# Second LayerNorm normalisation moved from the Vector engine to the Scalar engine, with new Pool statistics and reordered Sync, Scalar and Vector schedules

A Trainium2 kernel in raw Bass, reviewed for correctness before it was run.

## The reference

~~~python
import numpy as np
import jax
import jax.numpy as jnp
def _softmax(x, axis=-1):
    return jax.nn.softmax(x, axis=axis)
def _gelu(x):
    return jax.nn.gelu(x, approximate=True)
def _silu(x):
    return jax.nn.silu(x)
def _sigmoid(x):
    return jax.nn.sigmoid(x)
def _layernorm(x, axis=-1, eps=1e-05):
    m = jnp.mean(x, axis=axis, keepdims=True)
    v = jnp.var(x, axis=axis, keepdims=True)
    return (x - m) / jnp.sqrt(v + eps)
def _scatter_add(tgt, idx, src, axis=0):
    return tgt.at[idx].add(src)
def _segment_sum(src, seg, n):
    return jax.ops.segment_sum(src, seg, n)
kernel_name = 'mk_xattn_ffn_d1_seqx_r2_90cb10'
def setup_inputs(seed: int=0):
    np.random.seed(seed)
    _w = jnp.asarray
    def _rec_inputs():
        import jax
        import jax.numpy as jnp
        _rk = jax.random.key(seed)
        x = 7.22e-05 + 1 * jax.random.normal(jax.random.fold_in(_rk, 1), (2, 2048, 512), jnp.float32)
        _lenS = 2048 - jax.random.randint(jax.random.fold_in(_rk, 7), (2,), 0, max(1, 2048 // 4) + 1, jnp.int32)
        _lenS2 = 77 - jax.random.randint(jax.random.fold_in(_rk, 8), (2,), 0, max(1, 77 // 4) + 1, jnp.int32)
        _ctx_1024P = jax.random.normal(jax.random.fold_in(_rk, 11), (2, 16, 512), jnp.float32)
        _ctx_1024c = jax.random.dirichlet(jax.random.fold_in(_rk, 511), 0.3 * jnp.ones((16,), jnp.float32), (2, 77))
        _ctx_1024t = jnp.einsum('bsk,bkd->bsd', _ctx_1024c, _ctx_1024P)
        _ctx_1024t = _ctx_1024t * jax.lax.rsqrt(jnp.mean(jnp.square(_ctx_1024t)) + 1e-12) * 0.953939
        ctx_1024 = 2.81802e-05 + 1.00001 * (_ctx_1024t + 0.3 * jax.random.normal(jax.random.fold_in(_rk, 611), (2, 77, 512), jnp.float32))
        _validS = jnp.arange(2048)[None, :] < _lenS[:, None]
        _validS2 = jnp.arange(77)[None, :] < _lenS2[:, None]
        _causal = jnp.tril(jnp.ones((2048, 2048), dtype=bool))
        mask_BxS2_bk0 = jnp.logical_not(jnp.broadcast_to(_validS2[:, :], (2, 77)))
        return (x, ctx_1024, mask_BxS2_bk0)
    x, ctx_1024, mask_BxS2_bk0 = _rec_inputs()
    def _L0_xattn_setup():
        import jax, jax.numpy as jnp
        import numpy as np
        B, LQ, LKV = (8, 512, 1024)
        QDIM, KDIM, HID = (512, 512, 512)
        key = jax.random.key(seed)
        ks = jax.random.split(key, 12)
        s = lambda d: 1.0 / np.sqrt(d)
        return {'query': jax.random.normal(ks[0], (B, LQ, QDIM), jnp.float32), 'key_value': jax.random.normal(ks[1], (B, LKV, KDIM), jnp.float32), 'key_mask': jax.random.randint(ks[2], (B, LKV), 0, 2).astype(bool), 'Wq': jax.random.uniform(ks[3], (QDIM, HID), jnp.float32, -s(QDIM), s(QDIM)), 'bq': jax.random.uniform(ks[4], (HID,), jnp.float32, -s(QDIM), s(QDIM)), 'Wk': jax.random.uniform(ks[5], (KDIM, HID), jnp.float32, -s(KDIM), s(KDIM)), 'bk': jax.random.uniform(ks[6], (HID,), jnp.float32, -s(KDIM), s(KDIM)), 'Wv': jax.random.uniform(ks[7], (KDIM, HID), jnp.float32, -s(KDIM), s(KDIM)), 'bv': jax.random.uniform(ks[8], (HID,), jnp.float32, -s(KDIM), s(KDIM)), 'Wo': jax.random.uniform(ks[9], (HID, QDIM), jnp.float32, -s(HID), s(HID)), 'bo': jax.random.uniform(ks[10], (QDIM,), jnp.float32, -s(HID), s(HID))}
    _L0_xattn_all = _L0_xattn_setup()
    _L0_xattn_in = {k: v for k, v in _L0_xattn_all.items() if k in ('Wq', 'bq', 'Wk', 'bk', 'Wv', 'bv', 'Wo', 'bo')}
    del _L0_xattn_all
    def _L0_ffn_setup():
        import jax, jax.numpy as jnp
        import numpy as np
        INPUT_SIZE = 512
        OUTPUT_SIZE = 512
        key = jax.random.key(seed)
        kx, kt, kp, ktn, kpn = jax.random.split(key, 5)
        x = jax.random.normal(kx, (8, 1024, INPUT_SIZE), dtype=jnp.float32)
        theta = jax.random.normal(kt, (INPUT_SIZE, OUTPUT_SIZE), dtype=jnp.float32) * 0.02
        phi = jax.random.normal(kp, (INPUT_SIZE, OUTPUT_SIZE), dtype=jnp.float32) * 0.02
        theta_noise = jax.random.normal(ktn, (INPUT_SIZE, OUTPUT_SIZE), dtype=jnp.float32) * 0.01
        phi_noise = jax.random.normal(kpn, (INPUT_SIZE, OUTPUT_SIZE), dtype=jnp.float32) * 0.01
        return {'x': x, 'theta': theta, 'phi': phi, 'theta_noise': theta_noise, 'phi_noise': phi_noise}
    _L0_ffn_all = _L0_ffn_setup()
    _L0_ffn_in = {k: v for k, v in _L0_ffn_all.items() if k in ('theta', 'phi', 'theta_noise', 'phi_noise')}
    del _L0_ffn_all
    return {'x': x, 'ctx_1024': ctx_1024, 'mask_BxS2_bk0': mask_BxS2_bk0, 'L0_xattn_Wq': _L0_xattn_in['Wq'], 'L0_xattn_bq': _L0_xattn_in['bq'], 'L0_xattn_Wk': _L0_xattn_in['Wk'], 'L0_xattn_bk': _L0_xattn_in['bk'], 'L0_xattn_Wv': _L0_xattn_in['Wv'], 'L0_xattn_bv': _L0_xattn_in['bv'], 'L0_xattn_Wo': _L0_xattn_in['Wo'], 'L0_xattn_bo': _L0_xattn_in['bo'], 'L0_ffn_theta': _L0_ffn_in['theta'], 'L0_ffn_phi': _L0_ffn_in['phi'], 'L0_ffn_theta_noise': _L0_ffn_in['theta_noise'], 'L0_ffn_phi_noise': _L0_ffn_in['phi_noise']}
def reference(x, ctx_1024, mask_BxS2_bk0, L0_xattn_Wq, L0_xattn_bq, L0_xattn_Wk, L0_xattn_bk, L0_xattn_Wv, L0_xattn_bv, L0_xattn_Wo, L0_xattn_bo, L0_ffn_theta, L0_ffn_phi, L0_ffn_theta_noise, L0_ffn_phi_noise):
    import jax
    import jax.numpy as jnp
    def _L0_xattn_ref(query, key_value, key_mask, Wq, bq, Wk, bk, Wv, bv, Wo, bo):
        import jax, jax.numpy as jnp
        import numpy as np
        B, LQ, LKV = (8, 512, 1024)
        QDIM, KDIM, HID = (512, 512, 512)
        Q = query @ Wq + bq
        K = key_value @ Wk + bk
        V = key_value @ Wv + bv
        hid = Q.shape[-1]
        scores = jnp.einsum('bqh,bkh->bqk', Q, K) / jnp.sqrt(jnp.float32(hid))
        scores = jnp.where(key_mask[:, None, :], scores, jnp.float32(-1000000000.0))
        attn = jax.nn.softmax(scores, axis=-1)
        context = jnp.einsum('bqk,bkh->bqh', attn, V)
        return context @ Wo + bo
    def _L0_ffn_ref(x, theta, phi, theta_noise, phi_noise):
        import jax, jax.numpy as jnp
        import numpy as np
        INPUT_SIZE = 512
        OUTPUT_SIZE = 512
        real = jnp.einsum('bti,io->bto', x, jnp.cos(theta + theta_noise))
        imag = jnp.einsum('bti,io->bto', x, jnp.sin(phi + phi_noise))
        return jnp.sqrt(real * real + imag * imag)
    x = x + _L0_xattn_ref(_layernorm(x, axis=-1), ctx_1024, mask_BxS2_bk0, L0_xattn_Wq, L0_xattn_bq, L0_xattn_Wk, L0_xattn_bk, L0_xattn_Wv, L0_xattn_bv, L0_xattn_Wo, L0_xattn_bo)
    x = x + _L0_ffn_ref(_layernorm(x, axis=-1), L0_ffn_theta, L0_ffn_phi, L0_ffn_theta_noise, L0_ffn_phi_noise)
    return x
_drawn_inputs = setup_inputs
def setup_inputs(seed=0):
    import zlib
    import numpy as np
    out = dict(_drawn_inputs(seed))
    spreads = {}
    factors = {'L0_xattn_bq': 45.396,
     'L0_xattn_bk': 64.0,
     'L0_xattn_bv': 3.979,
     'L0_ffn_theta': 8.0,
     'L0_ffn_theta_noise': 8.0}
    for name, (base, spread) in spreads.items():
        noise = np.random.default_rng([zlib.crc32(name.encode()), seed]).standard_normal(out[name].shape)
        drawn = base * np.exp(spread * noise) if base else spread * noise
        out[name] = jnp.asarray(drawn.astype(out[name].dtype))
    for name, factor in factors.items():
        out[name] = (out[name] * factor).astype(out[name].dtype)
    return out
~~~

## The kernel before

This version passed the check below.

Parts that the change does not touch are left out, as marked.

~~~python
import math
from contextlib import ExitStack
import numpy as np
import concourse.bass as bass
from concourse import mybir
F32 = mybir.dt.float32
F16 = mybir.dt.float16
U8 = mybir.dt.uint8
ALU = mybir.AluOpType
ACT = mybir.ActivationFunctionType
AX = mybir.AxisListType
P = 128
BATCH, SEQ, DIM, KEYS = 2, 2048, 512, 77
HID = DIM
CH = DIM // P
TILES = 4
ROWS = TILES * P
GROUPS = BATCH * SEQ // ROWS
BLOCKS = GROUPS // BATCH
HALF = CH * DIM // 2
KK = BATCH * KEYS
LN_EPS = 1e-5
MASKED = 1e9
SM_SCALE = 1.0 / math.sqrt(HID)
H_SCALE = 256.0
W_SCALE = 4096.0
UNSCALE = 1.0 / (H_SCALE * W_SCALE)
P_SCALE = 4096.0
V_SCALE = 8192.0
TINY = 1e-30
STACK = 3 * KEYS
REST = STACK - P
ROUND = 1.5 * 2.0 ** 23
TURN_HI = 6.28125
TURN_LO = 2.0 * math.pi - TURN_HI
SIN_MAX = 3.1415925
def build(nc, x, xT, ctxT, mask, Wk, WqT, Wv, Wo, bq, bk, bv, bo, theta, theta_noise, phi, phi_noise, out):
    with ExitStack() as ctx:
        def sb(name, shape, dt=F32):
            return ctx.enter_context(nc.sbuf_tensor(name, shape, dt))
        def bank(name):
            return ctx.enter_context(nc.psum_tensor(name, [P, DIM], F32))
        def sem(name):
            return ctx.enter_context(nc.semaphore(name))
# ... lines 45 to 70 left out
        w_lo = [sb(f"w_lo{i}", [P, CH, DIM], F16) for i in range(2)]
        vw_scaled = sb("vw_scaled", [KEYS, BATCH, DIM])
        vw_lo = sb("vw_lo", [KEYS, BATCH, DIM], F16)
        vw_stack = [sb(f"vw_stack{i}", [P, BATCH, DIM], F16) for i in range(2)]
        ones_row = sb("ones_row", [1, P])
        key_max = sb("key_max", [KEYS, 1])
        vw_max = sb("vw_max", [1, 1])
        vw_max_all = sb("vw_max_all", [P, 1])
        vw_max_inv = sb("vw_max_inv", [P, 1])
        vw_scale = sb("vw_scale", [P, 1])
        total_scale = sb("total_scale", [P, 1])
        ident = sb("ident", [P, P])
        minus_half = sb("minus_half", [P, TILES])
        eps = sb("eps", [P, TILES])
        xb = [sb(f"xb{i}", [P, TILES, DIM]) for i in range(2)]
        xTb = sb("xTb", [P, CH, ROWS])
        stats1 = sb("stats1", [P, TILES, 6])
        mv1 = sb("mv1", [P, TILES, 2])
        veps1 = sb("veps1", [P, TILES])
        rstd1 = sb("rstd1", [P, TILES])
        logits = sb("logits", [P, TILES, KEYS])
        shifted = sb("shifted", [P, TILES, KEYS])
        top = sb("top", [P, TILES])
        probs = sb("probs", [P, TILES, KEYS])
        total = sb("total", [P, TILES])
        inv_total = sb("inv_total", [P, TILES])
        probsT = sb("probsT", [KEYS, ROWS])
        p_split = sb("p_split", [P, TILES, 2 * P], F16)
        pT = sb("pT", [P, 2 * TILES, P], F16)
        scaled_total = sb("scaled_total", [P, TILES])
        x2 = [sb(f"x2_{i}", [P, TILES, DIM]) for i in range(2)]
        stats2 = sb("stats2", [P, TILES, 6])
        mv2 = sb("mv2", [P, TILES, 2])
        veps2 = sb("veps2", [P, TILES])
        rstd2 = sb("rstd2", [P, TILES])
        h = [sb(f"h{i}", [P, DIM]) for i in range(2)]
        h_split = [sb(f"h_split{j}", [P, 2, DIM], F16) for j in range(TILES)]
        hT = [sb(f"hT{j}", [P, 2, CH, P], F16) for j in range(TILES)]
        sq_re = [sb(f"sq_re{i}", [P, DIM]) for i in range(2)]
        sq_im = [sb(f"sq_im{i}", [P, DIM]) for i in range(2)]
        power = wk
        result = wv
        re_bank = [bank("re0"), bank("re1")]
        im_bank = [bank("im0"), bank("im1")]
        score_bank = bank("score_bank")
        pT_bank = bank("pT_bank")
        att_bank = [bank("att0"), bank("att1")]
        prep = [re_bank[0], re_bank[1], im_bank[0], im_bank[1], score_bank, pT_bank, att_bank[0], att_bank[1]]
        ld_ctx, ld_wk, ld_wq, ld_wv, ld_wo = (sem(f"ld_{n}") for n in ("ctx", "wk", "wq", "wv", "wo"))
        ld_bq, ld_bk, ld_bv, ld_bo, ld_mask = (sem(f"ld_{n}") for n in ("bq", "bk", "bv", "bo", "mask"))
# ... lines 121 to 136 left out
        angle_step = sem("angle_step")
        angle_ready = sem("angle_ready")
        sine_made = sem("sine_made")
        w_hi_ready, w_ready = sem("w_hi_ready"), sem("w_ready")
        x_loaded = [sem("x_loaded0"), sem("x_loaded1")]
        xT_loaded, stored = sem("xT_loaded"), sem("stored")
        stats1_made, mean1_made, eps1_added, rstd1_made = (sem(f"{n}") for n in ("stats1_made", "mean1_made", "eps1_added", "rstd1_made"))
        scores_mm, scores_read, top_found, shifted_made = (sem(f"{n}") for n in ("scores_mm", "scores_read", "top_found", "shifted_made"))
        probs_made, total_made, inv_total_made = sem("probs_made"), sem("total_made"), sem("inv_total_made")
        pT_mm, pT_copied = sem("pT_mm"), sem("pT_copied")
        pad_made, p_hi_made, p_lo_made = sem("pad_made"), sem("p_hi_made"), sem("p_lo_made")
        pT_ready, total_scaled = sem("pT_ready"), sem("total_scaled")
        att_mm, x2_made = sem("att_mm"), sem("x2_made")
        stats2_made, mean2_made, eps2_added, rstd2_made = (sem(f"{n}") for n in ("stats2_made", "mean2_made", "eps2_added", "rstd2_made"))
        h_made, hi_made, lo_made = sem("h_made"), sem("hi_made"), sem("lo_made")
        transposes_sent = sem("transposes_sent")
        hT_ready = [sem(f"hT_ready{j}") for j in range(TILES)]
        re_mm, im_mm, re_squared, im_squared, power_made = (sem(f"{n}") for n in ("re_mm", "im_mm", "re_squared", "im_squared", "power_made"))
        root_made, result_made = sem("root_made"), sem("result_made")
        LAST = GROUPS - 1
        block = ctx.enter_context(nc.Block())
        @block.sync
        def _(sp):
            def load_x(batch, blk):
                sp.dma_start(xb[batch][:, :, :], x[batch, blk]).then_inc(x_loaded[batch], 16)
            def load_xT(batch, blk):
                sp.dma_start(xTb[:, :, :], xT[batch, blk]).then_inc(xT_loaded, 16)
            def load_angles(part, half):
                cols_ = slice(HALF * half, HALF * half + HALF)
# ... lines 166 to 182 left out
            def transpose_h(m, tiles):
                for j in tiles:
                    sp.wait_ge(lo_made, TILES * m + j + 1)
                    sp.sem_inc(transposes_sent, 1)
                    sp.dma_start_transpose(hT[j][:, :, :, :].rearrange("p s c r -> p (s c) r"),
                                           h_split[j][:, :, :].rearrange("p s d -> p (s d)")).then_inc(hT_ready[j], 16)
            def transpose_probs(m):
                sp.wait_ge(p_lo_made, m)
                sp.sem_inc(transposes_sent, 1)
                sp.dma_start_transpose(pT[:, :, :], p_split[:, :, :].rearrange("p t s -> p (t s)")).then_inc(pT_ready, 16)
            def step(n, batch, blk, load):
                if load:
                    sp.wait_ge(x2_made, TILES * (n + 1))
                    load_x(batch, blk)
                transpose_h(n, [2])
                if load:
                    sp.wait_ge(scores_mm, n + 2)
                    load_xT(batch, blk)
                if not isinstance(n, int) or n < LAST:
                    transpose_probs(n + 1)
                transpose_h(n, [3])
                sp.wait_ge(result_made, n)
                sp.dma_start(out[1 - batch, blk - 1 - (1 - batch)], result[:, :, :]).then_inc(stored, 16)
                if not isinstance(n, int) or n < LAST:
                    transpose_h(n + 1, [0, 1])
            transpose_h(0, [0, 1])
            sp.wait_ge(x2_made, TILES)
            load_x(0, 1)
            transpose_h(0, [2])
            sp.wait_ge(scores_mm, 2)
            load_xT(0, 1)
            transpose_h(0, [3])
            sp.wait_ge(vw_hi_ready, 1)
            sp.dma_start(vw_stack[1][REST - KEYS:REST, :, :],
                         vw_stack[0][0:KEYS, :, :]).then_inc(vw_stacked, 16)
# ... lines 218 to 222 left out
            with sp.Fori(0, 2) as i:
                step(2 * i + 1, 1, i + 1, True)
                step(2 * i + 2, 0, i + 2, True)
            step(5, 1, 3, True)
            step(6, 0, 4, False)
            step(7, 1, 4, False)
            for j in range(TILES):
                sp.wait_ge(result_made, LAST + j + 1)
                sp.dma_start(out[1, BLOCKS - 1, :, j, :], result[:, j, :]).then_inc(stored, 16)
            sp.wait_ge(stored, 16 * (LAST + TILES))
        @block.gpsimd
        def _(pool):
            nc.gpsimd.memset(minus_half[:, :], -0.5)
            nc.gpsimd.memset(eps[:, :], LN_EPS)
            nc.gpsimd.memset(p_split[:, :, STACK:2 * P], 0.0).then_inc(pad_made, 1)
            nc.gpsimd.memset(ones_row[:, :], 1.0)
            nc.gpsimd.memset(ident[:, :], 0.0).then_inc(consts_made, 1)
            pool.wait_ge(consts_made, 1)
            nc.gpsimd.affine_select(out=ident[:, :], in_=ident[:, :], compare_op=ALU.not_equal, fill=1.0,
                                    base=0, pattern=[[-1, P]], channel_multiplier=1).then_inc(consts_made, 1)
            def sum_angle(half):
                pool.wait_ge(ld_angle[1][half], 32)
                cols_ = slice(HALF * half, HALF * half + HALF)
                nc.gpsimd.tensor_tensor(angle_w[1][:, cols_], angle_w[1][:, cols_], angle_n[1][:, cols_],
                                        ALU.add).then_inc(angle_summed[1], 1)
            def rstd_of_x(m):
                pool.wait_ge(mean1_made, m + 1)
                nc.gpsimd.tensor_tensor(veps1[:, :], mv1[:, :, 1], eps[:, :], ALU.add).then_inc(eps1_added, 1)
                pool.wait_ge(eps1_added, m + 1)
                nc.gpsimd.tensor_tensor(rstd1[:, :], veps1[:, :], minus_half[:, :], ALU.pow).then_inc(rstd1_made, 1)
            def rstd_of_x2(m, j):
                pool.wait_ge(mean2_made, TILES * m + j + 1)
                nc.gpsimd.tensor_tensor(veps2[:, j:j + 1], mv2[:, j, 1:2], eps[:, 0:1], ALU.add).then_inc(eps2_added, 1)
                pool.wait_ge(eps2_added, TILES * m + j + 1)
                nc.gpsimd.tensor_tensor(rstd2[:, j:j + 1], veps2[:, j:j + 1], minus_half[:, 0:1], ALU.pow).then_inc(rstd2_made, 1)
            def step(m):
                rstd_of_x(m + 1)
                for j in range(TILES):
                    rstd_of_x2(m, j)
            sum_angle(0)
            rstd_of_x(0)
            sum_angle(1)
            for j in range(TILES):
                rstd_of_x2(0, j)
            rstd_of_x(1)
            pool.wait_ge(vw_hi_ready, 1)
            nc.gpsimd.tensor_tensor(vw_lo[:, :, :], vw_scaled[:, :, :], vw_stack[0][0:KEYS, :, :],
                                    ALU.subtract).then_inc(vw_lo_ready, 1)
            with pool.Fori(0, 3) as i:
                step(2 * i + 1)
                step(2 * i + 2)
            for j in range(TILES):
                rstd_of_x2(LAST, j)
        @block.tensor
        def _(pe):
# ... lines 278 to 301 left out
            def scores(m, batch):
                pe.wait_ge(xT_loaded, 16 * (m + 1))
                if not isinstance(m, int) or m > 0:
                    pe.wait_ge(scores_read, m)
                for j in range(TILES):
# ... lines 307 to 323 left out
            def feed(n, j, part):
                bank_ = (re_bank, im_bank)[part][j % 2]
                pe.wait_ge(hT_ready[j], 16 * (n + 1))
                if j >= 2 or not isinstance(n, int) or n > 0:
                    pe.wait_ge((re_squared, im_squared)[part], TILES * n + j - 1)
                for k in range(CH):
# ... lines 330 to 363 left out
            scores(1, 1)
            def step(n, batch, more=True):
                feed(n, 0, 0)
                feed(n, 0, 1)
# ... lines 368 to 400 left out
            with pe.Fori(0, 2) as i:
                step(2 * i + 1, 0)
                step(2 * i + 2, 1)
            step(5, 0)
            step(6, 1, False)
            for j in range(TILES):
                feed(LAST, j, 0)
                feed(LAST, j, 1)
        @block.scalar
        def _(act):
# ... lines 411 to 416 left out
            for c in range(CH):
                act.wait_ge(kT_mm, c + 1)
                nc.scalar.activation(kT[:, c, :], prep[c][:, 0:KK], ACT.Identity,
                                     bias=bias_k[:, c:c + 1]).then_inc(kT_ready, 1)
            def turns_of(part, half):
                u = 2 * part + half
# ... lines 423 to 426 left out
                nc.scalar.activation(turns[:, cols_], angle_w[part][:, cols_], ACT.Copy,
                                     bias=ROUND, scale=1.0 / (2.0 * math.pi)).then_inc(turns_rounded, 1)
                act.wait_ge(turns_rounded, u + 1)
                nc.scalar.activation(turns[:, cols_], turns[:, cols_], ACT.Copy, bias=-ROUND).then_inc(turns_made, 1)
            def sine(part, half):
                u = 2 * part + half
# ... lines 433 to 436 left out
                nc.scalar.activation(w_hi[part][:, :, :].rearrange("p c d -> p (c d)")[:, cols_], angle_n[part][:, cols_],
                                     ACT.Copy, scale=W_SCALE).then_inc(w_hi_ready, 1)
            def exps(m):
                if not isinstance(m, int) or m > 0:
                    act.wait_ge(total_made, m)
                act.wait_ge(shifted_made, m + 1)
                nc.scalar.activation(probs[:, :, :], shifted[:, :, :], ACT.Exp).then_inc(probs_made, 1)
            def high_probs(m):
                act.wait_ge(probs_made, m + 1)
                if not isinstance(m, int) or m > 1:
                    act.wait_ge(pT_ready, 16 * (m - 1))
                nc.scalar.activation(p_split[:, :, 0:2 * KEYS].rearrange("p t (s k) -> p t s k", s=2),
                                     probs[:, :, :].unsqueeze(2).to_broadcast([P, TILES, 2, KEYS]),
                                     ACT.Copy, scale=P_SCALE).then_inc(p_hi_made, 1)
            def high_half(m, j):
                act.wait_ge(h_made, TILES * m + j + 1)
                if not isinstance(m, int) or m > 0:
                    act.wait_ge(hT_ready[j], 16 * m)
                nc.scalar.activation(h_split[j][:, 0, :], h[j % 2][:, :], ACT.Copy, scale=H_SCALE).then_inc(hi_made, 1)
            def square(n, j, part):
                act.wait_ge((re_mm, im_mm)[part], TILES * n + j + 1)
                if j >= 2 or not isinstance(n, int) or n > 0:
                    act.wait_ge(power_made, TILES * n + j - 1)
                nc.scalar.activation((sq_re, sq_im)[part][j % 2][:, :], (re_bank, im_bank)[part][j % 2][:, :],
                                     ACT.Square, scale=UNSCALE).then_inc((re_squared, im_squared)[part], 1)
            def roots(n):
                act.wait_ge(power_made, TILES * (n + 1))
                nc.scalar.activation(power[:, :, :], power[:, :, :], ACT.Sqrt).then_inc(root_made, 1)
            turns_of(0, 0)
            turns_of(0, 1)
            for c in range(CH):
                act.wait_ge(a_mm, c + 1)
                nc.scalar.activation(a_raw[:, c, :], prep[4 + c][:, 0:KK], ACT.Copy, scale=SM_SCALE).then_inc(a_copied, 1)
                if c == 0:
                    sine(0, 0)
            sine(0, 1)
            act.wait_ge(ld_bv, 16)
            for c in range(CH):
                bank_ = prep[2 + c] if c < 2 else prep[3 + c]
                act.wait_ge(vT_mm, c + 1)
                nc.scalar.activation(vT[:, c, :], bank_[:, 0:KK], ACT.Identity,
                                     bias=bias_v[:, c:c + 1]).then_inc(vT_ready, 1)
            turns_of(1, 0)
            exps(0)
            act.wait_ge(pT_mm, 1)
            nc.scalar.activation(probsT[:, :], pT_bank[0:KEYS, :], ACT.Copy).then_inc(pT_copied, 1)
            turns_of(1, 1)
            sine(1, 0)
            high_half(0, 0)
            sine(1, 1)
            high_half(0, 1)
            act.wait_ge(vw_ready, 2)
            nc.scalar.activation(vw_scaled[:, :, :], vw[:, :, :], ACT.Abs).then_inc(vw_abs_made, 1)
            high_half(0, 2)
            high_half(0, 3)
            square(0, 0, 0)
            square(0, 1, 0)
            act.wait_ge(vw_scale_made, 2)
            nc.scalar.activation(vw_scaled[:, :, :], vw[:, :, :], ACT.Copy,
                                 scale=vw_scale[0:KEYS, 0:1]).then_inc(vw_scaled_made, 1)
            act.wait_ge(vw_scaled_made, 1)
            nc.scalar.activation(vw_stack[0][0:KEYS, :, :], vw_scaled[:, :, :], ACT.Copy).then_inc(vw_hi_ready, 1)
            exps(1)
            high_probs(1)
            square(0, 0, 1)
            square(0, 1, 1)
            square(0, 2, 0)
            square(0, 2, 1)
            high_half(1, 0)
            high_half(1, 1)
            square(0, 3, 0)
            high_half(1, 2)
            def step(n):
                exps(n + 1)
                high_probs(n + 1)
                square(n - 1, 3, 1)
                high_half(n, 3)
                roots(n - 1)
                square(n, 0, 0)
                square(n, 0, 1)
                square(n, 1, 0)
                square(n, 1, 1)
                square(n, 2, 0)
                high_half(n + 1, 0)
                square(n, 2, 1)
                high_half(n + 1, 1)
                square(n, 3, 0)
                high_half(n + 1, 2)
            with act.Fori(0, 3) as i:
                step(2 * i + 1)
                step(2 * i + 2)
            square(LAST - 1, 3, 1)
            high_half(LAST, 3)
            roots(LAST - 1)
            for j in range(TILES):
                square(LAST, j, 0)
                square(LAST, j, 1)
                act.wait_ge(power_made, TILES * LAST + j + 1)
                nc.scalar.activation(power[:, j, :], power[:, j, :], ACT.Sqrt).then_inc(root_made, 1)
        @block.vector
        def _(dve):
            nc.vector.memset(ones_mean[:, :], 1.0 / DIM).then_inc(v_consts, 1)
            nc.vector.memset(bq_cols[:, :, :], SM_SCALE).then_inc(v_consts, 1)
            dve.wait_ge(ld_bq, 16)
            dve.wait_ge(v_consts, 2)
            nc.vector.tensor_tensor(bq_cols[:, :, :], bq_cols[:, :, :],
                                    bias_q[:, :].unsqueeze(2).to_broadcast([P, CH, P]), ALU.mult).then_inc(v_consts, 1)
            dve.wait_ge(ld_mask, 16)
            nc.vector.tensor_copy(keep[:, :], mask8[:, :]).then_inc(v_consts, 1)
            dve.wait_ge(v_consts, 4)
            nc.vector.tensor_scalar(keep_off[:, :], keep[:, :], MASKED, -MASKED, ALU.mult, ALU.add).then_inc(v_consts, 1)
            def sum_angle(half):
                dve.wait_ge(ld_angle[0][half], 32)
# ... lines 550 to 553 left out
            def reduce_angle(part, half):
# ... lines 555 to 558 left out
                nc.vector.scalar_tensor_tensor(out=w, in0=k, scalar=-TURN_HI, in1=w,
                                               op0=ALU.mult, op1=ALU.add).then_inc(angle_step, 1)
                dve.wait_ge(angle_step, 2 * u + 1)
                nc.vector.scalar_tensor_tensor(out=w, in0=k, scalar=-TURN_LO, in1=w,
                                               op0=ALU.mult, op1=ALU.add).then_inc(angle_step, 1)
                dve.wait_ge(angle_step, 2 * u + 2)
                nc.vector.tensor_scalar(w, w, SIN_MAX, -SIN_MAX, ALU.min, ALU.max).then_inc(angle_ready, 1)
            def low_half_of_sine(part, half):
                dve.wait_ge(w_hi_ready, 2 * part + half + 1)
                cols_ = slice(HALF * half, HALF * half + HALF)
                nc.vector.scalar_tensor_tensor(
                    out=w_lo[part][:, :, :].rearrange("p c d -> p (c d)")[:, cols_], in0=angle_n[part][:, cols_],
                    scalar=W_SCALE, in1=w_hi[part][:, :, :].rearrange("p c d -> p (c d)")[:, cols_],
                    op0=ALU.mult, op1=ALU.subtract).then_inc(w_ready, 1)
            def stats_of_x(b, blk):
                dve.wait_ge(x_loaded[b], 16 * (blk + 1))
                for j in range(TILES):
                    last = nc.vector.bn_stats(stats1[:, j, :], xb[b][:, j, :])
# ... lines 577 to 581 left out
            def softmax_shift(m, b):
                dve.wait_ge(scores_mm, m + 1)
                dve.wait_ge(rstd1_made, m + 1)
                if not isinstance(m, int) or m > 0:
                    dve.wait_ge(shifted_made, m)
                for j in range(TILES):
                    last = nc.vector.scalar_tensor_tensor(
                        out=logits[:, j, :], in0=score_bank[:, KEYS * j:KEYS * j + KEYS], scalar=rstd1[:, j:j + 1],
                        in1=c_keys[:, KEYS * b:KEYS * b + KEYS], op0=ALU.mult, op1=ALU.add)
                last.then_inc(scores_read, 1)
                dve.wait_ge(scores_read, m + 1)
                nc.vector.tensor_reduce(top[:, :], logits[:, :, :], AX.X, ALU.max).then_inc(top_found, 1)
                dve.wait_ge(top_found, m + 1)
                if not isinstance(m, int) or m > 0:
                    dve.wait_ge(probs_made, m)
                nc.vector.tensor_tensor(shifted[:, :, :], logits[:, :, :],
                                        top[:, :].unsqueeze(2).to_broadcast([P, TILES, KEYS]),
                                        ALU.subtract).then_inc(shifted_made, 1)
            def softmax_total(m):
                dve.wait_ge(probs_made, m + 1)
                if not isinstance(m, int) or m > 0:
                    dve.wait_ge(inv_total_made, m)
                nc.vector.tensor_reduce(total[:, :], probs[:, :, :], AX.X, ALU.add).then_inc(total_made, 1)
                dve.wait_ge(total_made, m + 1)
                if not isinstance(m, int) or m > 0:
                    nc.vector.tensor_scalar(scaled_total[:, :], total[:, :], total_scale[:, 0:1], None,
                                            ALU.mult).then_inc(total_scaled, 1)
                    dve.wait_ge(total_scaled, m)
                    dve.wait_ge(x2_made, TILES * m)
# ... lines 611 to 613 left out
            def low_probs(m):
                dve.wait_ge(p_hi_made, m)
                nc.vector.scalar_tensor_tensor(out=p_split[:, :, 2 * KEYS:STACK], in0=probs[:, :, :], scalar=P_SCALE,
                                               in1=p_split[:, :, 0:KEYS], op0=ALU.mult,
                                               op1=ALU.subtract).then_inc(p_lo_made, 1)
            def residual(m, b, j):
                dve.wait_ge(att_mm, TILES * m + j + 1)
                dve.wait_ge(inv_total_made, m + 1)
                if not isinstance(m, int) or m > 1:
                    dve.wait_ge(result_made, m - 1)
                nc.vector.scalar_tensor_tensor(out=x2[b][:, j, :], in0=att_bank[j % 2][:, :], scalar=inv_total[:, j:j + 1],
                                               in1=xb[b][:, j, :], op0=ALU.mult, op1=ALU.add).then_inc(x2_made, 1)
                dve.wait_ge(x2_made, TILES * m + j + 1)
                nc.vector.bn_stats(stats2[:, j, :], x2[b][:, j, :]).then_inc(stats2_made, 1)
            def stats_ready(m, j):
                dve.wait_ge(stats2_made, TILES * m + j + 1)
            def mean_of_x2(m, j):
                nc.vector.bn_aggr(mv2[:, j, :], stats2[:, j, :]).then_inc(mean2_made, 1)
            def normalise(m, b, j):
                dve.wait_ge(rstd2_made, TILES * m + j + 1)
                if j >= 2 or not isinstance(m, int) or m > 0:
                    dve.wait_ge(lo_made, TILES * m + j - 1)
                nc.vector.tensor_scalar(h[j % 2][:, :], x2[b][:, j, :], mv2[:, j, 0:1], rstd2[:, j:j + 1],
                                        ALU.subtract, ALU.mult).then_inc(h_made, 1)
            def low_half(m, j):
                dve.wait_ge(hi_made, TILES * m + j + 1)
                nc.vector.scalar_tensor_tensor(out=h_split[j][:, 1, :], in0=h[j % 2][:, :],
                                               scalar=H_SCALE, in1=h_split[j][:, 0, :],
                                               op0=ALU.mult, op1=ALU.subtract).then_inc(lo_made, 1)
            def add_squares(n, j):
                dve.wait_ge(re_squared, TILES * n + j + 1)
                dve.wait_ge(im_squared, TILES * n + j + 1)
                if not isinstance(n, int) or n > 0:
                    dve.wait_ge(result_made, n)
                nc.vector.tensor_tensor(power[:, j, :], sq_re[j % 2][:, :], sq_im[j % 2][:, :],
                                        ALU.add).then_inc(power_made, 1)
            def finish(n, b):
                dve.wait_ge(root_made, n + 1)
                if not isinstance(n, int) or n > 0:
                    dve.wait_ge(stored, 16 * n)
                nc.vector.tensor_tensor(result[:, :, :], x2[b][:, :, :], power[:, :, :], ALU.add).then_inc(result_made, 1)
            sum_angle(0)
            sum_angle(1)
# ... lines 657 to 660 left out
            nc.vector.tensor_tensor(a_mid[:, :, :], a_raw[:, :, :],
                                    prep[1][:, 0:KK].unsqueeze(1).to_broadcast([P, CH, KK]),
                                    ALU.subtract).then_inc(a_centred, 1)
            dve.wait_ge(c_mm, 1)
            nc.vector.tensor_tensor(c_mid[:, :], prep[0][:, 0:KK], keep[:, :], ALU.mult).then_inc(a_centred, 1)
            dve.wait_ge(a_centred, 2)
            nc.vector.tensor_tensor(a_keys[:, :, :], a_mid[:, :, :],
                                    keep[:, :].unsqueeze(1).to_broadcast([P, CH, KK]), ALU.mult).then_inc(keys_ready, 1)
            dve.wait_ge(v_consts, 5)
            nc.vector.tensor_tensor(c_keys[:, :], c_mid[:, :], keep_off[:, :], ALU.add).then_inc(keys_ready, 1)
# ... lines 671 to 674 left out
            def values_ready(b):
                dve.wait_ge(vw_mm, b + 1)
                nc.vector.tensor_tensor(vw[:, b, :], prep[b][0:KEYS, :], bo_rows[:, :], ALU.add).then_inc(vw_ready, 1)
            reduce_angle(1, 0)
            softmax_shift(0, 0)
            softmax_total(0)
            dve.wait_ge(ld_bo, 16)
            values_ready(0)
            residual(0, 0, 0)
            stats_ready(0, 0)
            mean_of_x2(0, 0)
            reduce_angle(1, 1)
            residual(0, 0, 1)
            stats_ready(0, 1)
            normalise(0, 0, 0)
            mean_of_x2(0, 1)
            values_ready(1)
            low_half(0, 0)
            residual(0, 0, 2)
            stats_ready(0, 2)
            normalise(0, 0, 1)
            mean_of_x2(0, 2)
            residual(0, 0, 3)
            stats_ready(0, 3)
            low_half(0, 1)
            mean_of_x2(0, 3)
            dve.wait_ge(vw_abs_made, 1)
            nc.vector.tensor_reduce(key_max[:, :], vw_scaled[:, :, :].rearrange("p b d -> p (b d)"), AX.X,
                                    ALU.max).then_inc(key_max_made, 1)
            normalise(0, 0, 2)
            dve.wait_ge(key_max_mm, 1)
            nc.vector.tensor_reduce(vw_max[:, :], pT_bank[0:1, 0:KEYS], AX.X, ALU.max).then_inc(vw_max_made, 1)
            low_half_of_sine(1, 0)
            low_half(0, 2)
            normalise(0, 0, 3)
            low_half_of_sine(1, 1)
            low_half(0, 3)
            stats_of_x(1, 0)
            dve.wait_ge(stats1_made, 2)
            dve.wait_ge(vw_max_mm, 1)
            nc.vector.tensor_scalar(vw_max_all[:, :], pT_bank[:, P:P + 1], TINY, None, ALU.max).then_inc(vw_max_read, 1)
            mean_of_x(1)
            dve.wait_ge(vw_max_read, 1)
            nc.vector.reciprocal(vw_max_inv[:, :], vw_max_all[:, :]).then_inc(vw_max_read, 1)
            dve.wait_ge(vw_max_read, 2)
            nc.vector.tensor_scalar(vw_scale[:, :], vw_max_inv[:, :], V_SCALE, None, ALU.mult).then_inc(vw_scale_made, 1)
            nc.vector.tensor_scalar(total_scale[:, :], vw_max_inv[:, :], V_SCALE * P_SCALE, None,
                                    ALU.mult).then_inc(vw_scale_made, 1)
            softmax_shift(1, 1)
            add_squares(0, 0)
            low_probs(1)
            dve.wait_ge(vw_scale_made, 2)
            softmax_total(1)
            add_squares(0, 1)
            stats_of_x(0, 1)
            residual(1, 1, 0)
            stats_ready(1, 0)
            dve.wait_ge(stats1_made, 3)
            add_squares(0, 2)
            mean_of_x(2)
            mean_of_x2(1, 0)
            residual(1, 1, 1)
            stats_ready(1, 1)
            normalise(1, 1, 0)
            mean_of_x2(1, 1)
            low_half(1, 0)
            residual(1, 1, 2)
            stats_ready(1, 2)
            normalise(1, 1, 1)
            mean_of_x2(1, 2)
            low_half(1, 1)
            residual(1, 1, 3)
            stats_ready(1, 3)
            normalise(1, 1, 2)
            mean_of_x2(1, 3)
            low_half(1, 2)
            def step(n, b, blk):
                m, a = n + 1, 1 - b
                softmax_shift(m, a)
                normalise(n, b, 3)
                low_probs(m)
                softmax_total(m)
                add_squares(n - 1, 3)
                low_half(n, 3)
                finish(n - 1, a)
                add_squares(n, 0)
                if blk is not None:
                    stats_of_x(b, blk)
                    dve.wait_ge(stats1_made, m + 2)
                add_squares(n, 1)
                if blk is not None:
                    mean_of_x(m + 1)
                residual(m, a, 0)
                stats_ready(m, 0)
                residual(m, a, 1)
                mean_of_x2(m, 0)
                stats_ready(m, 1)
                normalise(m, a, 0)
                mean_of_x2(m, 1)
                add_squares(n, 2)
                low_half(m, 0)
                residual(m, a, 2)
                stats_ready(m, 2)
                normalise(m, a, 1)
                mean_of_x2(m, 2)
                low_half(m, 1)
                residual(m, a, 3)
                stats_ready(m, 3)
                normalise(m, a, 2)
                mean_of_x2(m, 3)
                low_half(m, 2)
            with dve.Fori(0, 2) as i:
                step(2 * i + 1, 1, i + 1)
                step(2 * i + 2, 0, i + 2)
            step(5, 1, 3)
            step(6, 0, None)
            normalise(LAST, 1, 3)
            add_squares(LAST - 1, 3)
            low_half(LAST, 3)
            finish(LAST - 1, 0)
            for j in range(TILES):
                add_squares(LAST, j)
                dve.wait_ge(root_made, LAST + j + 1)
                dve.wait_ge(stored, 16 * LAST)
                nc.vector.tensor_tensor(result[:, j, :], x2[1][:, j, :], power[:, j, :], ALU.add).then_inc(result_made, 1)
def kernel(x, ctx_1024, mask_BxS2_bk0, L0_xattn_Wq, L0_xattn_bq, L0_xattn_Wk, L0_xattn_bk, L0_xattn_Wv, L0_xattn_bv,
           L0_xattn_Wo, L0_xattn_bo, L0_ffn_theta, L0_ffn_phi, L0_ffn_theta_noise, L0_ffn_phi_noise):
    import concourse.bacc as bacc
    from concourse.bass_utils import run_bass_kernel_spmd
    def cols(w):
        w = np.asarray(w)
# ... lines 806 to 826 left out
    args = {k: nc.dram_tensor(f"in_{k}", a.shape, mybir.dt.from_np(a.dtype), kind="ExternalInput").ap()
            for k, a in arrays.items()}
    out = nc.dram_tensor("out_rows", (BATCH, BLOCKS, P, TILES, DIM), F32, kind="ExternalOutput").ap()
# ... lines 830 to 834 left out
~~~

## The change

The change takes the normalise step of the second LayerNorm off the busy Vector engine. Pool now also computes `shift2 = -mean * rstd`, and ScalarE produces `h` as one Identity activation with a per-partition scale and bias, just before it makes the fp16 high half. With the Vector queue lighter, tile 3 is normalised and split earlier, and its transpose goes out before the transpose of the probabilities. Residuals, statistics and squares are re-interleaved to keep the engines fed.

~~~diff
--- before.py
+++ after.py
@@ -81,8 +81,9 @@
         total_scale = sb("total_scale", [P, 1])
         ident = sb("ident", [P, P])
         minus_half = sb("minus_half", [P, TILES])
         eps = sb("eps", [P, TILES])
+        zero = sb("zero", [P, 1])
         xb = [sb(f"xb{i}", [P, TILES, DIM]) for i in range(2)]
         xTb = sb("xTb", [P, CH, ROWS])
         stats1 = sb("stats1", [P, TILES, 6])
         mv1 = sb("mv1", [P, TILES, 2])
@@ -102,8 +103,10 @@
         stats2 = sb("stats2", [P, TILES, 6])
         mv2 = sb("mv2", [P, TILES, 2])
         veps2 = sb("veps2", [P, TILES])
         rstd2 = sb("rstd2", [P, TILES])
+        minus_mean2 = sb("minus_mean2", [P, TILES])
+        shift2 = sb("shift2", [P, TILES])
         h = [sb(f"h{i}", [P, DIM]) for i in range(2)]
         h_split = [sb(f"h_split{j}", [P, 2, DIM], F16) for j in range(TILES)]
         hT = [sb(f"hT{j}", [P, 2, CH, P], F16) for j in range(TILES)]
         sq_re = [sb(f"sq_re{i}", [P, DIM]) for i in range(2)]
@@ -147,8 +150,9 @@
         pad_made, p_hi_made, p_lo_made = sem("pad_made"), sem("p_hi_made"), sem("p_lo_made")
         pT_ready, total_scaled = sem("pT_ready"), sem("total_scaled")
         att_mm, x2_made = sem("att_mm"), sem("x2_made")
         stats2_made, mean2_made, eps2_added, rstd2_made = (sem(f"{n}") for n in ("stats2_made", "mean2_made", "eps2_added", "rstd2_made"))
+        minus_mean2_made, shift2_made = sem("minus_mean2_made"), sem("shift2_made")
         h_made, hi_made, lo_made = sem("h_made"), sem("hi_made"), sem("lo_made")
         transposes_sent = sem("transposes_sent")
         hT_ready = [sem(f"hT_ready{j}") for j in range(TILES)]
         re_mm, im_mm, re_squared, im_squared, power_made = (sem(f"{n}") for n in ("re_mm", "im_mm", "re_squared", "im_squared", "power_made"))
@@ -194,14 +198,14 @@
                 if load:
                     sp.wait_ge(x2_made, TILES * (n + 1))
                     load_x(batch, blk)
                 transpose_h(n, [2])
+                transpose_h(n, [3])
+                if not isinstance(n, int) or n < LAST:
+                    transpose_probs(n + 1)
                 if load:
                     sp.wait_ge(scores_mm, n + 2)
                     load_xT(batch, blk)
-                if not isinstance(n, int) or n < LAST:
-                    transpose_probs(n + 1)
-                transpose_h(n, [3])
                 sp.wait_ge(result_made, n)
                 sp.dma_start(out[1 - batch, blk - 1 - (1 - batch)], result[:, :, :]).then_inc(stored, 16)
                 if not isinstance(n, int) or n < LAST:
                     transpose_h(n + 1, [0, 1])
@@ -233,8 +237,9 @@
         @block.gpsimd
         def _(pool):
             nc.gpsimd.memset(minus_half[:, :], -0.5)
             nc.gpsimd.memset(eps[:, :], LN_EPS)
+            nc.gpsimd.memset(zero[:, :], 0.0)
             nc.gpsimd.memset(p_split[:, :, STACK:2 * P], 0.0).then_inc(pad_made, 1)
             nc.gpsimd.memset(ones_row[:, :], 1.0)
             nc.gpsimd.memset(ident[:, :], 0.0).then_inc(consts_made, 1)
             pool.wait_ge(consts_made, 1)
@@ -252,10 +257,16 @@
                 nc.gpsimd.tensor_tensor(rstd1[:, :], veps1[:, :], minus_half[:, :], ALU.pow).then_inc(rstd1_made, 1)
             def rstd_of_x2(m, j):
                 pool.wait_ge(mean2_made, TILES * m + j + 1)
                 nc.gpsimd.tensor_tensor(veps2[:, j:j + 1], mv2[:, j, 1:2], eps[:, 0:1], ALU.add).then_inc(eps2_added, 1)
+                nc.gpsimd.tensor_tensor(minus_mean2[:, j:j + 1], zero[:, :], mv2[:, j, 0:1],
+                                        ALU.subtract).then_inc(minus_mean2_made, 1)
                 pool.wait_ge(eps2_added, TILES * m + j + 1)
                 nc.gpsimd.tensor_tensor(rstd2[:, j:j + 1], veps2[:, j:j + 1], minus_half[:, 0:1], ALU.pow).then_inc(rstd2_made, 1)
+                pool.wait_ge(minus_mean2_made, TILES * m + j + 1)
+                pool.wait_ge(rstd2_made, TILES * m + j + 1)
+                nc.gpsimd.tensor_tensor(shift2[:, j:j + 1], minus_mean2[:, j:j + 1], rstd2[:, j:j + 1],
+                                        ALU.mult).then_inc(shift2_made, 1)
             def step(m):
                 rstd_of_x(m + 1)
                 for j in range(TILES):
                     rstd_of_x2(m, j)
@@ -447,9 +458,14 @@
                     act.wait_ge(pT_ready, 16 * (m - 1))
                 nc.scalar.activation(p_split[:, :, 0:2 * KEYS].rearrange("p t (s k) -> p t s k", s=2),
                                      probs[:, :, :].unsqueeze(2).to_broadcast([P, TILES, 2, KEYS]),
                                      ACT.Copy, scale=P_SCALE).then_inc(p_hi_made, 1)
-            def high_half(m, j):
+            def high_half(m, b, j):
+                if j >= 2 or not isinstance(m, int) or m > 0:
+                    act.wait_ge(lo_made, TILES * m + j - 1)
+                act.wait_ge(shift2_made, TILES * m + j + 1)
+                nc.scalar.activation(h[j % 2][:, :], x2[b][:, j, :], ACT.Identity,
+                                     bias=shift2[:, j:j + 1], scale=rstd2[:, j:j + 1]).then_inc(h_made, 1)
                 act.wait_ge(h_made, TILES * m + j + 1)
                 if not isinstance(m, int) or m > 0:
                     act.wait_ge(hT_ready[j], 16 * m)
                 nc.scalar.activation(h_split[j][:, 0, :], h[j % 2][:, :], ACT.Copy, scale=H_SCALE).then_inc(hi_made, 1)
@@ -481,15 +497,15 @@
             act.wait_ge(pT_mm, 1)
             nc.scalar.activation(probsT[:, :], pT_bank[0:KEYS, :], ACT.Copy).then_inc(pT_copied, 1)
             turns_of(1, 1)
             sine(1, 0)
-            high_half(0, 0)
+            high_half(0, 0, 0)
             sine(1, 1)
-            high_half(0, 1)
+            high_half(0, 0, 1)
             act.wait_ge(vw_ready, 2)
             nc.scalar.activation(vw_scaled[:, :, :], vw[:, :, :], ACT.Abs).then_inc(vw_abs_made, 1)
-            high_half(0, 2)
-            high_half(0, 3)
+            high_half(0, 0, 2)
+            high_half(0, 0, 3)
             square(0, 0, 0)
             square(0, 1, 0)
             act.wait_ge(vw_scale_made, 2)
             nc.scalar.activation(vw_scaled[:, :, :], vw[:, :, :], ACT.Copy,
@@ -501,33 +517,33 @@
             square(0, 0, 1)
             square(0, 1, 1)
             square(0, 2, 0)
             square(0, 2, 1)
-            high_half(1, 0)
-            high_half(1, 1)
+            high_half(1, 1, 0)
+            high_half(1, 1, 1)
             square(0, 3, 0)
-            high_half(1, 2)
-            def step(n):
+            high_half(1, 1, 2)
+            high_half(1, 1, 3)
+            def step(n, b):
                 exps(n + 1)
                 high_probs(n + 1)
                 square(n - 1, 3, 1)
-                high_half(n, 3)
                 roots(n - 1)
                 square(n, 0, 0)
                 square(n, 0, 1)
                 square(n, 1, 0)
                 square(n, 1, 1)
                 square(n, 2, 0)
-                high_half(n + 1, 0)
+                high_half(n + 1, 1 - b, 0)
                 square(n, 2, 1)
-                high_half(n + 1, 1)
+                high_half(n + 1, 1 - b, 1)
                 square(n, 3, 0)
-                high_half(n + 1, 2)
+                high_half(n + 1, 1 - b, 2)
+                high_half(n + 1, 1 - b, 3)
             with act.Fori(0, 3) as i:
-                step(2 * i + 1)
-                step(2 * i + 2)
+                step(2 * i + 1, 1)
+                step(2 * i + 2, 0)
             square(LAST - 1, 3, 1)
-            high_half(LAST, 3)
             roots(LAST - 1)
             for j in range(TILES):
                 square(LAST, j, 0)
                 square(LAST, j, 1)
@@ -628,14 +644,8 @@
             def stats_ready(m, j):
                 dve.wait_ge(stats2_made, TILES * m + j + 1)
             def mean_of_x2(m, j):
                 nc.vector.bn_aggr(mv2[:, j, :], stats2[:, j, :]).then_inc(mean2_made, 1)
-            def normalise(m, b, j):
-                dve.wait_ge(rstd2_made, TILES * m + j + 1)
-                if j >= 2 or not isinstance(m, int) or m > 0:
-                    dve.wait_ge(lo_made, TILES * m + j - 1)
-                nc.vector.tensor_scalar(h[j % 2][:, :], x2[b][:, j, :], mv2[:, j, 0:1], rstd2[:, j:j + 1],
-                                        ALU.subtract, ALU.mult).then_inc(h_made, 1)
             def low_half(m, j):
                 dve.wait_ge(hi_made, TILES * m + j + 1)
                 nc.vector.scalar_tensor_tensor(out=h_split[j][:, 1, :], in0=h[j % 2][:, :],
                                                scalar=H_SCALE, in1=h_split[j][:, 0, :],
@@ -685,29 +695,25 @@
             mean_of_x2(0, 0)
             reduce_angle(1, 1)
             residual(0, 0, 1)
             stats_ready(0, 1)
-            normalise(0, 0, 0)
             mean_of_x2(0, 1)
             values_ready(1)
             low_half(0, 0)
             residual(0, 0, 2)
             stats_ready(0, 2)
-            normalise(0, 0, 1)
             mean_of_x2(0, 2)
             residual(0, 0, 3)
             stats_ready(0, 3)
             low_half(0, 1)
             mean_of_x2(0, 3)
             dve.wait_ge(vw_abs_made, 1)
             nc.vector.tensor_reduce(key_max[:, :], vw_scaled[:, :, :].rearrange("p b d -> p (b d)"), AX.X,
                                     ALU.max).then_inc(key_max_made, 1)
-            normalise(0, 0, 2)
             dve.wait_ge(key_max_mm, 1)
             nc.vector.tensor_reduce(vw_max[:, :], pT_bank[0:1, 0:KEYS], AX.X, ALU.max).then_inc(vw_max_made, 1)
             low_half_of_sine(1, 0)
             low_half(0, 2)
-            normalise(0, 0, 3)
             low_half_of_sine(1, 1)
             low_half(0, 3)
             stats_of_x(1, 0)
             dve.wait_ge(stats1_made, 2)
@@ -734,62 +740,55 @@
             mean_of_x(2)
             mean_of_x2(1, 0)
             residual(1, 1, 1)
             stats_ready(1, 1)
-            normalise(1, 1, 0)
             mean_of_x2(1, 1)
             low_half(1, 0)
             residual(1, 1, 2)
             stats_ready(1, 2)
-            normalise(1, 1, 1)
             mean_of_x2(1, 2)
             low_half(1, 1)
             residual(1, 1, 3)
             stats_ready(1, 3)
-            normalise(1, 1, 2)
             mean_of_x2(1, 3)
             low_half(1, 2)
             def step(n, b, blk):
                 m, a = n + 1, 1 - b
                 softmax_shift(m, a)
-                normalise(n, b, 3)
+                low_half(n, 3)
                 low_probs(m)
                 softmax_total(m)
                 add_squares(n - 1, 3)
-                low_half(n, 3)
                 finish(n - 1, a)
                 add_squares(n, 0)
                 if blk is not None:
                     stats_of_x(b, blk)
+                residual(m, a, 0)
+                stats_ready(m, 0)
+                if blk is not None:
                     dve.wait_ge(stats1_made, m + 2)
                 add_squares(n, 1)
                 if blk is not None:
                     mean_of_x(m + 1)
-                residual(m, a, 0)
-                stats_ready(m, 0)
+                mean_of_x2(m, 0)
                 residual(m, a, 1)
-                mean_of_x2(m, 0)
                 stats_ready(m, 1)
-                normalise(m, a, 0)
+                low_half(m, 0)
                 mean_of_x2(m, 1)
-                add_squares(n, 2)
-                low_half(m, 0)
                 residual(m, a, 2)
                 stats_ready(m, 2)
-                normalise(m, a, 1)
+                add_squares(n, 2)
                 mean_of_x2(m, 2)
                 low_half(m, 1)
                 residual(m, a, 3)
                 stats_ready(m, 3)
-                normalise(m, a, 2)
+                low_half(m, 2)
                 mean_of_x2(m, 3)
-                low_half(m, 2)
             with dve.Fori(0, 2) as i:
                 step(2 * i + 1, 1, i + 1)
                 step(2 * i + 2, 0, i + 2)
             step(5, 1, 3)
             step(6, 0, None)
-            normalise(LAST, 1, 3)
             add_squares(LAST - 1, 3)
             low_half(LAST, 3)
             finish(LAST - 1, 0)
             for j in range(TILES):
~~~

## The check

The check is the build for the chip, then a run in the instruction-level simulator with its race detector on. The run must end, and the outputs must be finite and agree with the reference within bounds. The ways it can end:

A. it passes
B. a data race: two accesses to the same memory (SBUF, PSUM or DRAM) that nothing orders, a PSUM bank conflict among them
C. a semaphore race: a wait that different increments can meet, or an increment or clear that is not ordered with a wait and can change what the wait sees
D. deadlock or hang: instructions wait on each other for ever, whether the build finds the cycle, the simulator stops, or the run times out
E. NaN or inf turns up in an output or on the way
F. wrong values: finite, but they differ from the reference by more than the check allows
G. a read of memory that was never written or still holds another tile's data, or an access out of bounds
H. the build refuses the kernel: no space, an operand or instruction that the hardware rules do not allow, or a check of the builder such as low-precision accumulation
I. the chip stops the program with an error

## The review, before the run

**New Pool values.** `zero` is set before the `ident` memset that raises `consts_made`, and Pool waits for that, as it already does for `eps`. `minus_mean2`, `rstd2` and `shift2` are chained by `minus_mean2_made` and `rstd2_made`, each at `TILES * m + j + 1`. ScalarE waits `shift2_made`, which also covers `rstd2`, `x2` and `mv2`. Safe.

**Reuse of the [P,1] columns.** Pool rewrites column j for m+1 only after `mean_of_x2(m+1, j)`. On Vector that follows `low_half(m, j)`, which waited `hi_made`, which follows ScalarE's wait on `h_made`. So the reads of `rstd2`, `shift2` and `mv2` are finished. `stats2` and ScalarE's read of `x2[b]` are closed by the same chain.

**`h[j % 2]`.** ScalarE waits `lo_made >= TILES * m + j - 1`, so the low half two tiles earlier has completed. The high-half read completed before that. Safe.

**Batches.** ScalarE `step(2 * i + 1, 1)` handles group 2i+2 with `1 - b = 0`, and the next call handles 2i+3 with 1. The preamble uses `high_half(1, 1, j)`. Correct.

**Deadlock.** Vector `low_half(m, 0)` needs `high_half(m, 0)`, which sits behind `square(n, 2, 0)`. That needs `power_made` 4n+1, already issued. `high_half(m, 1 - b, 3)` needs `mean_of_x2(m, 3)` and `low_half(m, 1)`, and neither waits on the next `exps`. Vector emits `mean_of_x(m + 1)` before `mean_of_x2(m, 0)`, matching Pool's order. `load_xT` now follows `transpose_probs(n + 1)`, which needs `scores(n+1)`. No cycle found.

**Numerics and build.** `x * rstd - mean * rstd` in fp32 is harmless here. Scale and bias as [P,1] operands are legal for an activation, as the Trainium skill page "ScalarE: Activation LUTs" states. Three tiny tiles and two semaphores fit.

**`hT[j]` reuse: the least trusted place.** The transpose for group n overwrites `hT[j]`, while PE reads `hT[j]` in both `feed(n-1, j, 0)` and `feed(n-1, j, 1)`. `transpose_h` waits only on `lo_made`. It has no wait on `im_mm` or `re_mm`, so the protection comes through engine order.

- Tiles 0, 1 and 2: `low_half(m, j)` follows `add_squares(n, j)` on Vector. That waits `im_squared`, so the imaginary feed has finished. Still true.
- Tile 3 before the change: Vector ran `add_squares(n - 1, 3)` and then `low_half(n, 3)`. ScalarE ran `square(n - 1, 3, 1)` and then `high_half(n, 3)`. Either one ordered `feed(n-1, 3, 1)` before the transpose.
- Tile 3 after the change: both are reversed. ScalarE runs `high_half(n, ..., 3)` at the end of step n-1, after `square(n-1, 3, 0)` but before `square(n-1, 3, 1)`. Vector runs `low_half(n, 3)` right after `softmax_shift`, ahead of `add_squares(n - 1, 3)`. Sync sends the tile 3 transpose without an intervening wait on either.

With n = 2: `lo_made` reaches 12 without anything having waited for `im_mm` 8, the end of `feed(1, 3, 1)`. The real feed is covered by `re_mm` 8; the imaginary feed reads the same `hT[3]`.

What remains is PE order. Vector has waited for `attend`-type work (`att_mm` 12) and `scores_mm` 4. If PE issues either after `feed(1, 3, 1)`, the race is closed. That part of the PE step is not shown.

The ScalarE and Vector queues suggest otherwise. Both put softmax work for the next group ahead of the tile 3 imaginary square and sum, which fits scores issued before `feed(n, 3, 1)`. In that case DMA writes `hT[3]` while PE may still read it. The tail keeps the safe order, `add_squares(LAST - 1, 3)` then `low_half(LAST, 3)`; the loop does not.

Chances: A 0.31, B 0.55, C 0.02, D 0.05, E 0.01, F 0.03, G 0.01, H 0.01, I 0.01.

Forecast: B.

## The result

The version failed with a data race.

~~~text
RaceCondition: Single-core race (core 0)
WRITE(hT3) without proper synchronization with prior op READ(hT3) which is PE instruction #336, but this WRITE is only synchronized with PE instructions through #334. The current op is SDMA packets on HWDGE queue of SP (qSPDynamicHW) engines 0,1,2,3,4,5,6,7,8,9,10,11,12,13,14,15 (#39 on engine 0).
Prior Instruction I-902 :  PE Matmult out=[dt.float32@im1_set:[[512, 128], [1, 512]]] in=[dt.float16@w_lo1_set:[[2048, 128], [1, 512]], dt.float16@hT3_set:[[1024, 128], [1, 128]]] start_tensor_calc=False stop_tensor_calc=False tile_size=(128, 128) tile_position=(0, 0) 
Current Instruction I-177 :  SP DmaTransposeAnt out=[dt.float16@hT3_set:[[1024, 128], [128, 8], [1, 128]]] in=[dt.float16@h_split3_set:[[1024, 128], [1, 1024]]] tile_src_rows=16 tile_src_cols=128  update:S[hT_ready3]+=16
~~~

## The repair

A later version passed the same check. Against the failing version:

~~~diff
--- before.py
+++ after.py
@@ -193,21 +193,21 @@
             def transpose_probs(m):
                 sp.wait_ge(p_lo_made, m)
                 sp.sem_inc(transposes_sent, 1)
                 sp.dma_start_transpose(pT[:, :, :], p_split[:, :, :].rearrange("p t s -> p (t s)")).then_inc(pT_ready, 16)
             def step(n, batch, blk, load):
                 if load:
                     sp.wait_ge(x2_made, TILES * (n + 1))
                     load_x(batch, blk)
                 transpose_h(n, [2])
-                transpose_h(n, [3])
                 if not isinstance(n, int) or n < LAST:
                     transpose_probs(n + 1)
+                transpose_h(n, [3])
                 if load:
                     sp.wait_ge(scores_mm, n + 2)
                     load_xT(batch, blk)
                 sp.wait_ge(result_made, n)
                 sp.dma_start(out[1 - batch, blk - 1 - (1 - batch)], result[:, :, :]).then_inc(stored, 16)
                 if not isinstance(n, int) or n < LAST:
                     transpose_h(n + 1, [0, 1])
             transpose_h(0, [0, 1])
             sp.wait_ge(x2_made, TILES)
@@ -748,22 +748,22 @@
             mean_of_x2(1, 2)
             low_half(1, 1)
             residual(1, 1, 3)
             stats_ready(1, 3)
             mean_of_x2(1, 3)
             low_half(1, 2)
             def step(n, b, blk):
                 m, a = n + 1, 1 - b
                 softmax_shift(m, a)
-                low_half(n, 3)
                 low_probs(m)
                 softmax_total(m)
                 add_squares(n - 1, 3)
+                low_half(n, 3)
                 finish(n - 1, a)
                 add_squares(n, 0)
                 if blk is not None:
                     stats_of_x(b, blk)
                 residual(m, a, 0)
                 stats_ready(m, 0)
                 if blk is not None:
                     dve.wait_ge(stats1_made, m + 2)
                 add_squares(n, 1)
~~~

## Which parts matter

Each of these was run through the same check:

- only the part of the repair at lines 202 to 205 (from `transpose_h(n, [3])`) of the failing version: failed with a data race, as before
- only the part of the repair at lines 757 to 757 (from `low_half(n, 3)`) of the failing version: deadlocked ("DeadlockException: Deadlock detected! / simulate(): machine quiescent with 7 timeline(s) still parked — deadlock: /   core 0 I-133: parked on SemWait { wait: SyncWait { sync_type: semaphore, id: 180, ant_name: Some("lo_made"), wait_mode: sem_ge_reg, wait_value: None, wait_reg: Some("SP_tmp_130") }, receive_overhead_ns: 0 }")
- only the part of the repair at lines 761 to 761 (from `finish(n - 1, a)`) of the failing version: failed with a data race ("RaceCondition: Single-core race (core 0) / WRITE(h_split3) without proper synchronization with prior op READ(h_split3) that updates hT_ready3 to 32, but this WRITE only waited on hT_ready3 >= 16. The prior op is SDMA packets on HWDGE queue of SP (qSPDynamicHW) engines 0,1,2,3,4,5,6,7,8,9,10,11,12,13,14,15 (#31 on engine 0). / Prior Instruction I-134 :  SP DmaTransposeAnt out=[dt.float16@hT3_set:[[1024, 128], [128, 8], [1, 128]]] in=[dt.float16@h_split3_set:[[1024, 128], [1, 1024]]] tile_src_rows=16 tile_src_cols=128  update:S[hT_ready3]+=16")
- the repair without its part at lines 202 to 205 (from `transpose_h(n, [3])`) of the failing version: passed the check
- the repair without its part at lines 757 to 757 (from `low_half(n, 3)`) of the failing version: failed with a data race ("RaceCondition: Single-core race (core 0) / READ(h_split3) without proper synchronization with prior op WRITE(h_split3) which is DVE instruction #124, but this READ is only synchronized with DVE instructions through #119. The current op is SDMA packets on HWDGE queue of SP (qSPDynamicHW) engines 0,1,2,3,4,5,6,7,8,9,10,11,12,13,14,15 (#32 on engine 0). / Prior Instruction I-2085 : DVE TensorScalarPtr wait:S[hi_made]>=R[DVE_tmp_2060] out=[dt.float16@h_split3_set+512:[[1024, 128], [1, 512]]] in=[dt.float32@h1_set:[[512, 128], [1, 512]], 256, dt.float16@h_spl")
- the repair without its part at lines 761 to 761 (from `finish(n - 1, a)`) of the failing version: deadlocked ("DeadlockException: Deadlock detected! / simulate(): machine quiescent with 7 timeline(s) still parked — deadlock: /   core 0 I-171: parked on SemWait { wait: SyncWait { sync_type: semaphore, id: 180, ant_name: Some("lo_made"), wait_mode: sem_ge_reg, wait_value: None, wait_reg: Some("SP_tmp_168") }, receive_overhead_ns: 0 }")

## Why

**The missing edge.** Sync's transpose of tile 3 overwrites `hT[3]` and waits only for `sp.wait_ge(lo_made, TILES * m + j + 1)`. Nothing in `transpose_h` waits for PE to finish reading the old contents. That protection came from where `low_half(n, 3)` stood in Vector's queue.

Before the change, `low_half(n, 3)` came after `add_squares(n - 1, 3)`. That call waits `im_squared`, which `square(n - 1, 3, 1)` raises after waiting `im_mm`. So `lo_made` implied that the imaginary feed had ended. After the change, `low_half(n, 3)` follows `softmax_shift(m, a)` directly. ScalarE's order, a second cover, went in the same change: `high_half(n + 1, 1 - b, 3)` now ends a step, ahead of the next step's `square(n - 1, 3, 1)`.

**The message.** A matmul reading `hT3` into `im1` belongs to `feed(…, 3, 1)`, since bank 1 with tile 3 and part 1 fits nothing else. The trip can be counted. The run with only the line-761 part has the same Sync code, and there the tile 3 transpose that raises `hT_ready3` to 32 (n = 1) is #31 on engine 0. Eight Sync DMAs follow: probabilities for group 2, `load_xT`, the store, tiles 0 and 1 of group 2, `load_x`, tile 2, tile 3. If each counts once, #39 is `transpose_h(2, [3])`.

It waits for `lo_made` 12. That is four low halves for group 0, four for group 1, three for group 2 in the step n = 1, and then `low_half(2, 3)`. The twelfth is issued without a wait for `im_squared` 8, so `feed(1, 3, 1)` is unordered with the write. That agrees with PE #336 read but only #334 covered.

**The repair.** The cure is the Vector move: delete `low_half(n, 3)` at line 757 and put it back after `add_squares(n - 1, 3)`. It restores the chain `im_mm`, `im_squared`, Vector order, `lo_made`, Sync. This is a real ordering and does not merely silence the check. ScalarE's new order can stay.

The Sync reordering at 202 to 205 is not what cures the race: alone it still races, and the repair without it passes. The two Vector halves need each other.

- Adding without deleting splits tile 3 twice. In the first loop trip `lo_made` reaches 8 at the early copy, so Sync may transpose, while the late copy still writes `h_split3`. ScalarE's `high_half(1, 1, 3)` had waited only `hT_ready[3]` 16, and the message prints that the write had waited for no more. With the Sync part added, the same doubling is reported as a read racing the write.
- Deleting without adding leaves `lo_made` short. In Sync, `transpose_h(n, [3])` stands before `transpose_probs(n + 1)`. In Vector, `residual(m, a, 0)` stands before `low_half(m, 0)`, the next increment. Sync waits for `lo_made` 8 with 7 present. Vector waits in the residual for `att_mm`, which presumably needs `pT_ready` from the transpose Sync has not reached. I-133, just before the I-134 of the other run, fits that place.
- With the Sync part as well, `low_half(2, 0)` can supply the 8, and the count stays one short. By the code Sync should then stop at `transpose_h(2, [2])`, wanting 11 with 10 present; the message prints no value.

**Not settled.** PE's loop order is left out, so what ends at #334 is unknown, as is why the transpose for n = 1 raised no report. The `pT_ready` wait on PE is inferred.

## On a chip

Yes, it could do harm: the transpose could put group 2's data into `hT[3]` while PE still reads group 1's, giving wrong imaginary products with no wait to stop it. This rests on the code and on the Trainium skill page "Trainium Architecture — The Big Picture", which says engines synchronise only through semaphores and calls unsynchronised access to the same memory a real hazard. Whether the two would overlap in time on a chip is not shown.

## The review in hindsight

The review was right, in letter and in cause. The deciding step was to treat `hT[j]` as a buffer with no wait of its own and to ask, tile by tile, which earlier wait stood in for one. For tiles 0 to 2 it found `add_squares(n, j)` ahead of `low_half(m, j)`. For tile 3 it found "both are reversed", on ScalarE and on Vector.

It then worked n = 2 with numbers, `lo_made` 12 against `im_mm` 8, and separated the real feed (covered by `re_mm` 8) from the imaginary one. The message names `im1` and `hT3`, and the DMA count puts the write at n = 2. It also said that only PE's own order, in lines not shown, could close the race, which was the correct remaining doubt.

The review's deadlock pass was not contradicted: the version ran into the race, not a hang, but the report came at n = 2, so this run does not show the later steps. No real flaw shows.

## What to carry to other kernels

When an operation moves earlier in an engine's queue, list every wait it used to stand behind and ask which buffers relied on them, including buffers that the operation itself never touches. A DMA that overwrites a matmul operand needs a chain back to the last matmul that reads it, and here that chain was only the place of calls in the Vector and ScalarE queues. When the producer of a counted semaphore is moved, delete and insert together: a doubled increment raced and a missing one deadlocked.
